# A change to a kernel

A Trainium2 kernel in raw Bass. Each change is traced through the code before it is run; then its result is given, and at the end why.

## The inputs

The reference program's inputs, by name, type and shape:

~~~text
x: float32 [12500, 128]
src: int32 [200000]
dst: int32 [200000]
edge_attr_128: float32 [200000, 128]
edge_attr_13: float32 [200000, 13]
edge_attr_16: float32 [200000, 16]
edge_type_8: int32 [200000]
L0_gnn_W: float32 [128, 128]
L0_gnn_att_src: float32 [128]
L0_gnn_att_dst: float32 [128]
L0_gnn_bias: float32 [128]
L0_gnn_gamma: float32 [128]
L0_gnn_beta: float32 [128]
L1_gnn_W: float32 [128, 128]
L1_gnn_att_src: float32 [4, 32]
L1_gnn_att_dst: float32 [4, 32]
L1_gnn_W_edge: float32 [13, 128]
L1_gnn_att_edge: float32 [4, 32]
L1_gnn_bias: float32 [128]
L1_gnn_ln_gamma: float32 [128]
L1_gnn_ln_beta: float32 [128]
L2_gnn_u: float32 [64, 128]
L2_gnn_W1: float32 [384, 128]
L2_gnn_b1: float32 [128]
L2_gnn_W2: float32 [128, 128]
L2_gnn_b2: float32 [128]
L2_gnn_W3: float32 [128, 128]
L2_gnn_b3: float32 [128]
L3_gnn_W_rel: float32 [8, 128, 128]
L3_gnn_W_self_w: float32 [128, 128]
L3_gnn_W_self_b: float32 [128]
~~~

## The kernel

This version passes the check below. Parts that the changes do not touch are left out, as marked.

~~~python
from typing import Callable
from contextlib import ExitStack
from dataclasses import dataclass
import math
import numpy as np
import concourse.bass as bass
from concourse import mybir
F32 = mybir.dt.float32
I32 = mybir.dt.int32
ALU = mybir.AluOpType
ACT = mybir.ActivationFunctionType
AX = mybir.AxisListType.X
P = 128
D = 128
GC = 16
GK = 8
GS = GC // GK
BIG = 1.0e30
EPS = 1e-5
SLOPE = 0.2
def padded_sizes(n_nodes, n_edges):
    nj = -(-n_nodes // P)
    ec = -(-n_edges // (P * GC)) * GC
    return nj, ec
def chunk_len(ep):
    return min((d for d in range(1, ep + 1) if ep % d == 0), key=lambda d: abs(d - math.sqrt(ep)))
@dataclass
class Programs:
    sync: Callable
    scalar: Callable
    gpsimd: Callable
    vector: Callable
    tensor: Callable
class Signal:
    def __init__(self, sem, base=0):
        self.sem, self.base = sem, base
    def at(self, n):
        return self.sem, self.base + n
class Steps(Signal):
    n = 0
    def up(self):
        self.n += 1
        return self.n
def build(nc, io, n_nodes, n_edges):
    NJ, EC = padded_sizes(n_nodes, n_edges)
# ... lines 46 to 51 stand in the diff
    JB = max(d for d in range(1, 8) if NJ % d == 0)
    NK = NJ // JB
    NREL = io["W_rel"].shape[0]
    EF = io["ea13"].shape[-1]
    HALVES = [(0, min(4, JB))] + ([(4, JB - 4)] if JB > 4 else [])
    NH = len(HALVES)
    def dram(name, shape, dt=F32):
        return nc.dram_tensor(name, list(shape), dt).ap()
    class Layer:
        def __init__(self, name, heads, edge_terms, beside=0):
            self.name = name
            self.H, self.C = heads, D // heads
            self.NW = heads * (self.C + 1)
            self.M0 = self.NW
            self.A0 = self.NW + heads
            self.AE = heads if edge_terms else 0
            self.W = self.A0 + self.AE
            self.WN = self.NW + self.AE
            self.WS = self.W + beside
            self.table = dram(f"table_{name}", [NP, self.W])
            self.sums = dram(f"sums_{name}", [EP + NV + 1, self.WS])
            self.dst_logit = dram(f"dst_logit_{name}", [EP + NP, heads])
            self.node_logit = dram(f"node_logit_{name}", [NP, heads])
    A = Layer("a", 1, False, D)
    B = Layer("b", io["b_att_src"].shape[0], True)
    attr_turned = dram("attr_turned", [P, NK, JB * P])
    normed_b = dram("normed_b", [NP, D])
    table_rel = dram("table_rel", [NP * NREL, D])
    sums_rel = dram("sums_rel", [EP + NV + 1, D])
    keep_row = dram("keep_row", [1, NV])
    cut_row = dram("cut_row", [1, NV])
    dst_float = dram("dst_float", [NCH, CH])
    ctx = ExitStack()
    n_buffers = [0]
    shared = {}
    def sem(name):
        return Signal(ctx.enter_context(nc.semaphore(name)))
    def sem_of(kind, total):
        if kind not in shared:
            shared[kind] = [ctx.enter_context(nc.semaphore(kind)), 0]
        signal = Signal(*shared[kind])
        shared[kind][1] += total
        return signal
    def turns(n, depth, slot):
        return (n - slot + depth - 1) // depth
# ... lines 97 to 102 left out
    ps = ctx.enter_context(nc.psum_tensor("ps", [P, 8, 512], F32))
# ... lines 104 to 107 left out
    dst_first = sb_kept("dst_first", [P, 1], I32)
    keep = sb_kept("keep", [P, EC])
    head_row = sb_kept("head_row", [P, GK], I32)
    sum_row = sb_kept("sum_row", [P, NJ], I32)
    start_row = sb_kept("start_row", [P, NJ], I32)
    has = sb_kept("has", [P, NJ])
    no_edge = sb_kept("no_edge", [P, NJ])
    inv_deg = sb_kept("inv_deg", [P, NJ])
    mean_rs = sb_kept("mean_rs", [P, NJ])
    mean_nb = sb_kept("mean_nb", [P, NJ])
    node_a = sb_kept("node_logit_a", [P, NJ, A.H])
    node_b = sb_kept("node_logit_b", [P, NJ, B.H])
    stats = sb_kept("stats", [P, 2, JB, 6])
    mv = sb_kept("mv", [P, 2, JB, 2])
    std = sb_kept("std", [P, 2, JB])
    until_edges_b = ExitStack()
    sb_edges = buffers(until_edges_b)
    src = sb_edges("src_i", [P, EC], I32)
    cut = sb_edges("cut", [P, EC])
    spread = sb_edges("head_spread", [B.H + 1, B.WN])
    spread_a = sb_edges("head_spread_a", [A.H, A.WN])
    stage_done = sem("stage_done")
    scattered_a, scattered_b = sem("scattered_a"), sem("scattered_b")
    step = Steps(ctx.enter_context(nc.semaphore("vector_step")))
    def finish_stage(e, n):
        e.drain().then_inc(stage_done.sem, 1)
        e.wait_ge(*stage_done.at(4 * n))
    def follow_stage(e, n):
        e.wait_ge(*stage_done.at(4 * n))
    def bc(ap, shape):
        return ap.broadcast_to(shape)
    def over_nodes(ap):
        return bc(ap.unsqueeze(1), [P, JB, D])
    def span(k):
        return slice(k * JB, (k + 1) * JB)
    def chunk(ap, k):
        return ap[:, span(k), :]
    def inside(k):
# ... lines 146 to 173 stand in the diff
        def __init__(self, L, sb, w_dram, att_src, att_dst):
            self.L, self.w_dram, self.att_src, self.att_dst = L, w_dram, att_src, att_dst
            self.w = sb("w_plain", [P, L.H, L.C])
            self.att = sb("att", [P, 2, L.H, L.C])
            self.prod = sb("w_att", [P, 2, L.H, L.C])
            self.ext = sb("w_ext", [P, L.W + L.H])
            self.loaded = sem_of("layer_weights_loaded", 48)
            self.ready = sem_of("layer_weights_ready", 1)
        def load(self, e):
            L = self.L
            e.dma_start(self.w[:, :, :], self.w_dram.rearrange("k (h c) -> k h c", h=L.H)).then_inc(self.loaded.sem, 16)
            for i, att in enumerate((self.att_src, self.att_dst)):
                e.dma_start(self.att[:, i, :, :].rearrange("p h c -> p (h c)"),
                            att.broadcast_to([P, D])).then_inc(self.loaded.sem, 16)
        def extend(self, e, step):
            L, ext = self.L, self.ext
            e.memset(ext[:, :], 0.0).then_inc(step.sem, 1)
            zeroed = step.up()
            e.wait_ge(*self.loaded.at(48))
            for i in range(2):
                e.tensor_tensor(self.prod[:, i, :, :], self.w[:, :, :], self.att[:, i, :, :],
                                ALU.mult).then_inc(step.sem, 1)
                step.up()
            e.wait_ge(*step.at(zeroed))
            e.tensor_copy(ext[:, 0:L.NW].rearrange("p (h c) -> p h c", h=L.H)[:, :, 0:L.C],
                          self.w[:, :, :]).then_inc(step.sem, 1)
            step.up()
            e.wait_ge(*step.at(step.n - 1))
            e.tensor_reduce(ext[:, L.M0:L.M0 + L.H], self.prod[:, 0, :, :], AX, ALU.add).then_inc(step.sem, 1)
            step.up()
            e.wait_ge(*step.at(step.n))
            e.tensor_reduce(ext[:, L.W:L.W + L.H], self.prod[:, 1, :, :], AX, ALU.add).then_inc(self.ready.sem, 1)
    class Table:
        def __init__(self, L, sb, weights, node_l, bias=None):
            self.L, self.weights, self.node_l, self.bias = L, weights, node_l, bias
            self.WX = L.W + L.H
            self.hn = sb("hn", [P, 2, JB, D])
            self.hT = sb("hT", [P, 2, JB * P])
            self.rows = sb("rows", [P, 2, JB, L.W])
            self.varied = sem_of("table_var", NK)
            self.rooted = sem_of("table_root", NK)
            self.scaled = sem_of("table_scale", NK)
            self.normed = sem_of("table_normed", NK)
            self.transposed = sem_of("table_transposed", NK)
            self.turned_v = sem_of("table_turned_vector", NK)
            self.turned_s = sem_of("table_turned_scalar", NK)
            self.projected = sem_of("table_projected", NK)
            self.copied = sem_of("table_copied", NK)
            self.filled = sem_of("table_filled", NK)
            self.stored = [sem_of(f"table_stored{i}", 16 * turns(NK, 2, i)) for i in range(2)]
            self.logits_stored = sem_of("table_logits_stored", 16)
# ... lines 225 to 270 left out
        def s_turn(self, e, k):
# ... lines 272 to 275 left out
            e.activation(self.hT[:, k % 2, i * P:(i + n) * P], ps[:, 1, 0:n * P], ACT.Copy).then_inc(self.turned_s.sem, 1)
# ... lines 277 to 288 left out
        def s_copy(self, e, k):
# ... lines 290 to 293 left out
            for i in range(0, JB, 3):
                n = min(3, JB - i)
                at = ps[:, 2 + i // 3, 0:n * WX].rearrange("p (n w) -> p n w", w=WX)
                e.activation(self.rows[:, k % 2, i:i + n, :], at[:, :, 0:L.W], ACT.Copy)
                done = e.activation(self.node_l[:, k * JB + i:k * JB + i + n, :], at[:, :, L.W:WX], ACT.Copy)
            done.then_inc(self.copied.sem, 1)
        def v_fill(self, e, k):
            L = self.L
            one = self.rows[:, k % 2, :, 0:L.NW].rearrange("p j (h c) -> p j h c", h=L.H)[:, :, :, L.C]
            e.wait_ge(*self.copied.at(k + 1))
            e.memset(one, 1.0).then_inc(self.filled.sem, 1)
        def v_rows(self, e, k):
# ... lines 306 to 314 left out
            for i, n, at in parts:
                done = e.tensor_tensor(self.rows[:, k % 2, i:i + n, :], at[:, :, 0:L.W],
                                       bc(self.bias[:, :].unsqueeze(1), [P, n, L.W]), ALU.add)
            done.then_inc(self.filled.sem, 1)
        def q_store(self, e, k):
            e.wait_ge(*self.filled.at(k + 1))
            e.dma_start(self.L.table.rearrange("(p j) w -> p j w", j=NJ)[:, span(k), :],
                        self.rows[:, k % 2, :, :]).then_inc(self.stored[k % 2].sem, 16)
# ... lines 323 to 330 left out
    def graph_stage(local):
# ... lines 332 to 380 left out
        def sync(e):
# ... lines 382 to 394 left out
            for sums in (A.sums, B.sums, sums_rel):
                width = sums.shape[1]
                e.dma_start(sums[EP + NV:EP + NV + 1, :], zero[0:1, 0:width]).then_inc(zero_stored.sem, 16)
# ... lines 398 to 446 left out
        def vector(e):
# ... lines 448 to 484 left out
            def edge_places():
                then(e.memset(keep[:, 0:1], 0.0))
                t = then(e.tensor_tensor(keep[:, 1:EC], dst_f[:, 1:EC], dst_f[:, 0:EC - 1], ALU.is_equal))
                yield
                e.wait_ge(*step.at(t))
                then(e.tensor_scalar(cut[:, :], keep[:, :], BIG, -BIG, ALU.mult, ALU.add))
# ... lines 491 to 494 left out
                e.tensor_tensor(keep_all[:, :], prev_f[:, :], strands(dst_f[:, :], NC - 1), ALU.is_equal
# ... lines 496 to 500 left out
                by_strand = [P, GK, NC]
                t = then(e.tensor_tensor(tmp_e[:, :].rearrange("p (k c) -> p k c", c=NC),
                                         dst_f[:, :].rearrange("p (k c) -> p k c", c=NC),
                                         bc(strands(dst_f[:, :], 0).unsqueeze(2), by_strand), ALU.is_equal))
                e.wait_ge(*step.at(t))
                t = then(e.tensor_reduce(hc[:, :], tmp_e[:, :].rearrange("p (k c) -> p k c", c=NC), AX, ALU.add))
                e.wait_ge(*step.at(t))
                t = then(e.tensor_scalar(hc[:, :], hc[:, :], -1.0, float(NV), ALU.add, ALU.mult))
# ... lines 509 to 570 left out
            t = then(e.tensor_scalar(s2[:, :], s1[:, :], 1.0 / NC, None, ALU.mult))
# ... lines 572 to 578 left out
            t = then(e.scalar_tensor_tensor(s3[:, :], s2[:, :], float(-NC), s1[:, :], ALU.mult, ALU.add))
            e.wait_ge(*step.at(t))
            then(e.tensor_scalar(s6[:, :], s3[:, :], float(NC), None, ALU.is_ge))
# ... lines 582 to 587 left out
            t = then(e.tensor_scalar(s3[:, :], s2[:, :], float(NC), None, ALU.mult))
# ... lines 589 to 593 left out
            t = then(e.scalar_tensor_tensor(s1[:, :], s1[:, :], float(NV), s2[:, :], ALU.mult, ALU.add))
# ... lines 595 to 599 left out
            t = then(e.scalar_tensor_tensor(s2[:, :], s2[:, :], -float(EP + NV), s1[:, :], ALU.add, ALU.add))
# ... lines 601 to 603 left out
            t = then(e.tensor_scalar(s2[:, :], s2[:, :], float(EP + NV), None, ALU.add))
# ... lines 605 to 615 left out
    class Expand:
        def __init__(self, L, sb, dst_l, scattered):
            self.L, self.dst_l, self.scattered = L, dst_l, scattered
            self.at_first = sb("first_logit", [P, L.H])
            self.loaded = sem_of("dst_logits_loaded", 16)
            self.first = sem_of("first_logit", 16)
            self.keep_near = sem_of("keep_near", 1)
            self.near = ps[:, 0:4, :].rearrange("p b v -> p (b v)")[:, 0:EC]
            self.spread = ps[:, 4:8, :].rearrange("p b v -> p (b v)")[:, 0:EC]
# ... lines 625 to 632 left out
        def s_near(self, e):
            e.activation(self.near, keep[:, :], ACT.Copy).then_inc(self.keep_near.sem, 1)
# ... lines 635 to 676 left out
    def expand_b_stage(expand, edge_logit):
        terms_summed = sem("edge_terms_summed")
        def vector(e):
            expand.v_spread(e, edge_logit)
            for ap in (keep[:, :], expand.near):
# ... lines 682 to 700 left out
    class Crossing:
        def __init__(self, kind, tail, state, decay, head, banks, state_free, decay_free):
            self.tail, self.state, self.decay, self.head = tail, state, decay, head
            self.first, self.second = banks
            self.state_free, self.decay_free = state_free, decay_free
            self.row_loaded = sem_of(f"{kind}_row_loaded", 16)
            self.for_tensor = sem_of(f"{kind}_for_tensor", 1)
            self.by_tensor = sem_of(f"{kind}_by_tensor", 2)
            self.added = sem_of(f"{kind}_row_ready", 1)
        def q_load(self, e):
            for signal in self.decay_free:
                e.wait_ge(*signal)
            e.dma_start(self.decay[:, 0:NV], keep_row.broadcast_to([P, NV])).then_inc(self.row_loaded.sem, 16)
# ... lines 714 to 718 left out
        def t_return(self, e):
            e.wait_ge(*self.for_tensor.at(1))
            before = by_strand(self.state[:, 0:NV])
# ... lines 722 to 725 left out
        def v_copy(self, e):
# ... lines 727 to 731 left out
            e.tensor_copy(in_order(self.state[:, 1:NV + 1]), blocks(ps[:, self.first:self.first + NB, :])
                          ).then_inc(step.sem, 1)
            self.copied = step.up()
        def v_scan(self, e):
            state = self.state[:, 1:NV + 1]
            e.wait_ge(*self.row_loaded.at(16))
            e.wait_ge(*step.at(self.copied))
            e.tensor_tensor_scan(state, self.decay[:, 0:NV], state, 0.0, ALU.mult, ALU.add).then_inc(self.for_tensor.sem, 1)
# ... lines 740 to 743 left out
    class SoftmaxCrossing:
        def __init__(self, L, sb, spread, tail, state, state2, decay, xs, head, free, beside=None):
            self.L, self.spread, self.tail = L, spread, tail
            self.state, self.state2, self.decay, self.xs, self.head, self.free = state, state2, decay, xs, head, free
            self.rest, self.beside = L.WN - P, beside
            self.m = sb("border_max", [P, 2, GK, L.H])
            self.ex = sb("border_ex", [P, 2, GK, L.H])
            self.mx = sb("border_mx", [P, GK, L.H])
            self.row_loaded = sem_of("cross_row_loaded", 32 if L.AE else 16)
            self.head_fetched = sem_of("cross_head_fetched", 16 * GK)
            self.row_stored = sem_of("cross_row_stored", 16)
            self.for_tensor = sem_of("cross_for_tensor", 3)
            self.by_tensor = sem_of("cross_by_tensor", 6)
            self.for_exp = sem_of("cross_for_exp", 3)
            self.by_exp = sem_of("cross_by_exp", 3)
            self.by_scalar = sem_of("cross_by_scalar", 2)
            self.row_ready = sem_of("cross_row_ready", 1)
        def q_load(self, e):
# ... lines 762 to 764 left out
            e.dma_start(self.decay[0:H, 0:NV], cut_row.broadcast_to([H, NV])).then_inc(self.row_loaded.sem, 16)
            if self.L.AE:
                e.dma_start(self.decay[H:H + 1, 0:NV], keep_row).then_inc(self.row_loaded.sem, 16)
        def p_head(self, e):
            for signal in self.free["head"]:
                e.wait_ge(*signal)
            for k in range(GK):
                e.indirect_dma_start(out=self.head[:, k, :], out_offset=None, in_=self.L.sums[0:EP, :],
                                     in_offset=bass.IndirectOffsetOnAxis(ap=head_row[:, k:k + 1], axis=0)
                                     ).then_inc(self.head_fetched.sem, 16)
        def q_row(self, e):
# ... lines 776 to 778 left out
            e.dma_start(border_rows(self.L.sums), self.head[:, :, :]).then_inc(self.row_stored.sem, 16)
            e.wait_ge(*self.row_stored.at(16))
        def scalar(self, e):
            H, WN, rest = self.L.H, self.L.WN, self.rest
            e.wait_ge(*self.for_exp.at(1))
            e.activation(self.decay[0:H, 0:NV], self.decay[0:H, 0:NV], ACT.Exp).then_inc(self.by_exp.sem, 1)
# ... lines 785 to 787 left out
            e.activation(in_order(self.state2[0:rest, 1:NV + 1]), blocks(ps[0:rest, 0:NB, :]), ACT.Copy
# ... lines 789 to 793 left out
            e.activation(self.xs[:, 0:3 * whole, :].rearrange("p (b t) w -> p b (t w)", t=3), ps[:, 5:5 + whole, 0:3 * WN],
                         ACT.Copy)
            e.activation(self.xs[:, 3 * whole:GK, :].rearrange("p t w -> p (t w)"),
                         ps[:, 5 + whole, 0:(GK - 3 * whole) * WN], ACT.Copy).then_inc(self.by_scalar.sem, 1)
        def tensor(self, e):
            L, H, WN, rest = self.L, self.L.H, self.L.WN, self.rest
            M0, terms = L.M0, L.H + (1 if L.AE else 0)
            def decays(bank, columns, n):
                for i in range(NB):
                    done = e.matmul(ps[0:n, bank + i, :], self.spread[0:terms, columns],
# ... lines 804 to 810 left out
            for i in range(2):
                run = by_strand(self.state2[0:H, i:NV + i])
# ... lines 813 to 829 left out
            before = by_strand(self.state[:, 0:NV])
# ... lines 831 to 833 left out
            before = by_strand(self.state2[0:rest, 0:NV])
# ... lines 835 to 840 left out
        def vector(self, e):
# ... lines 842 to 857 left out
            t = then(e.tensor_copy(in_order(state2[0:H, 1:NV + 1]), blocks(ps[0:H, 0:NB, :])))
            e.wait_ge(*self.row_loaded.at(32 if L.AE else 16))
            e.wait_ge(*step.at(t))
            e.tensor_tensor_scan(state2[0:H, 1:NV + 1], decay[0:H, 0:NV], state2[0:H, 1:NV + 1], -BIG, ALU.add,
                                 ALU.max).then_inc(self.for_tensor.sem, 1)
            e.wait_ge(*self.for_tensor.at(1))
            t = then(e.tensor_tensor(decay[0:H, 0:NV], decay[0:H, 0:NV], state2[0:H, 0:NV], ALU.add))
            e.wait_ge(*step.at(t))
            e.tensor_tensor(decay[0:H, 0:NV], decay[0:H, 0:NV], state2[0:H, 1:NV + 1], ALU.subtract
# ... lines 867 to 880 left out
            t = then(e.tensor_copy(in_order(state[:, 1:NV + 1]), blocks(ps[:, 6:6 + NB, :])))
            e.wait_ge(*step.at(t))
            then(e.tensor_tensor_scan(state[:, 1:NV + 1], ps[:, 2:2 + NB, :].rearrange("d b v -> d (b v)"),
                                      state[:, 1:NV + 1], 0.0, ALU.mult, ALU.add))
            e.wait_ge(*self.by_tensor.at(5))
            e.wait_ge(*self.by_scalar.at(1))
            e.tensor_tensor_scan(state2[0:rest, 1:NV + 1], ps[0:rest, 4:4 + NB, :].rearrange("d b v -> d (b v)"),
                                 state2[0:rest, 1:NV + 1], 0.0, ALU.mult, ALU.add).then_inc(self.for_tensor.sem, 1)
# ... lines 889 to 905 left out
    def attention_edges(L, sb, dst_l, edge_logit, first, attr=None, feat_dram=None, proj=None):
        H, C, NW, M0 = L.H, L.C, L.NW, L.M0
        NS = 6 if attr is None else 5
        last = (NG - 1) % NS
        rows = sb("edge_rows", [P, NS, GC, L.WS])
        z = sb("z", [P, 2, GS, GK, H])
        wd = sb("weight_decay", [P, 2, 2, GC, H])
        old = ps[:, 0:3, :].rearrange("p b v -> p (b v)")[:, 0:GK * NW].rearrange("p (k w) -> p k w", k=GK)
        factors = ps[:, 7, 0:2 * GC * H].rearrange("p (i c h) -> p i c h", i=2, c=GC)
        stored = [sem_of(f"edges_stored{i}", 16 * turns(NG, NS, i)) for i in range(NS)]
        exped = sem_of("edges_exped", NG + GS - 1)
        for_exp = sem_of("edges_for_exp", NG + GS - 1)
        summed = sem_of("edges_summed", NG)
        gathers = Gathers(NS)
        def parts(g):
            return [(0, GS)] if g < NG - 1 else [(t, t + 1) for t in range(GS)]
        def spare(i):
            s = (NG - NS + i) % NS
            return rows[:, s, :, :].rearrange("p k w -> p (k w)"), [stored[s].at(16 * turns(NG, NS, s))]
# ... lines 925 to 927 left out
        tail = rows[:, last, GC - GK:GC, :]
        beside = None
        if attr is not None:
            attrs = rows[:, :, :, L.W:L.WS]
            old_attr = ps[:, 5:7, :].rearrange("p b (t d) -> p (b t) d", d=D)
            keep_now = ps[:, 3, 0:GC].rearrange("p (t k) -> p t k", t=GS)
# ... lines 934 to 936 left out
            beside = Crossing("beside", tail[:, :, L.W:L.WS], xs[:, GK * L.WN:GK * L.WN + NV + 1], decay[:, NV:2 * NV],
                              heads_of_strands[:, :, L.W:L.WS], (5, 0), xs_free, decay_free)
        crossing = SoftmaxCrossing(L, sb, spread if L.AE else spread_a, tail, states[:, 0:NV + 1],
                                   states[:, NV + 1:2 * NV + 2], decay,
# ... lines 941 to 943 left out
        if feat_dram is not None:
            feats = sb("feats", [P, 2, GC, EF])
            prod = sb("feat_prod", [P, GC, B.H, EF])
# ... lines 947 to 949 left out
        def gpsimd(e):
            for g in range(NG):
# ... lines 952 to 955 left out
                for i in range(GC):
                    at = natural(g, i)
                    e.indirect_dma_start(
                        out=rows[:, s, i, 0:L.W], out_offset=None, in_=L.table,
                        in_offset=bass.IndirectOffsetOnAxis(ap=src[:, at:at + 1], axis=0)
                    ).then_inc(gathers.landed(g, i).sem, 16)
                    if g == 0 and i == GC // 2:
# ... lines 963 to 966 left out
        def sync(e):
# ... lines 968 to 979 left out
            for g in range(NG):
# ... lines 981 to 991 left out
                e.dma_start(sum_rows(L.sums, g), rows[:, g % NS, :, :].rearrange("p (t k) w -> p t (k w)", t=GS)
# ... lines 993 to 996 left out
        def scalar(e):
            for g in range(NG):
                R = rows[:, g % NS, :, :]
                at = wd[:, g % 2, :, :, :]
                if attr is not None:
                    if g >= 1:
                        e.wait_ge(*attr_summed.at(g))
                    e.activation(keep_now, group_columns(keep[:, :], g), ACT.Copy).then_inc(keep_copied.sem, 1)
# ... lines 1005 to 1008 left out
                if L.AE:
                    e.activation(R[:, :, L.A0:L.W].rearrange("p (t k) h -> p t k h", t=GS),
                                 group_columns_of_heads(edge_logit[:, :, :], g), ACT.Copy).then_inc(terms_copied.sem, 1)
            crossing.scalar(e)
        def vector(e):
# ... lines 1014 to 1018 left out
            def steps(ap):
                return ap.rearrange("p (t k) w -> p t k w", t=GS)
            def before(g, t):
                g, t = (g, t - 1) if t else (g - 1, GS - 1)
                return steps(rows[:, g % NS, :, :])[:, t, :, :]
            def attr_times(g, t):
# ... lines 1025 to 1028 left out
                elif attr_step:
# ... lines 1030 to 1034 left out
            def attr_plus(g, t):
                if g == 0 and t == 0:
                    return
                now = steps(rows[:, g % NS, :, :])[:, t, :, L.W:L.WS]
                e.wait_ge(*step.at(attr_step[-1]))
                done = e.tensor_tensor(now, now, old_attr, ALU.add)
                if t == GS - 1:
                    done.then_inc(attr_summed.sem, 1)
                else:
                    attr_step.append(then(done))
            def join(g, t):
                if g == 0 and t == 0:
                    return
                now = steps(rows[:, g % NS, :, :])[:, t, :, 0:NW]
                if t == 0:
                    e.wait_ge(*summed.at(g))
                elif join_step:
                    e.wait_ge(*step.at(join_step[-1]))
                decay_now = factors[:, 1, t * GK:(t + 1) * GK, :]
                done = then(e.tensor_tensor(heads(old), heads(before(g, t)), bc(decay_now.unsqueeze(3), [P, GK, H, C + 1]),
                                            ALU.mult))
                e.wait_ge(*step.at(done))
                done = e.tensor_tensor(now, now, old, ALU.add)
                if t == GS - 1:
                    done.then_inc(summed.sem, 1)
                else:
                    join_step.append(then(done))
            attr_step, join_step = [], []
            if feat_dram is not None:
                then(e.tensor_copy(proj_near, proj[:, :, :]))
                e.wait_ge(*step.at(step.n))
            for g in range(NG):
                b = g % 2
                R = rows[:, g % NS, :, :]
                maxima = steps(R)[:, :, :, M0:M0 + H]
                early = attr is not None and g < NG - 1
                decay_log = wd[:, b, 1, :, :].rearrange("p (t k) h -> p t k h", t=GS)
                weight_log = wd[:, b, 0, :, :].rearrange("p (t k) h -> p t k h", t=GS)
                logit = group_columns_of_heads(dst_l[:, :, :], g)
                if attr is not None and g == NG - 1:
                    for t in range(GS):
                        attr_times(g, t)
                        attr_plus(g, t)
                    beside.v_copy(e)
# ... lines 1079 to 1085 stand in the diff
                    if early:
                        attr_times(g, 0)
                    e.wait_ge(*step.at(t_logit))
                    t_logit = then(e.scalar_tensor_tensor(z[:, b, ts, :, :], z[:, b, ts, :, :], SLOPE, z[:, b, ts, :, :],
                                                          ALU.mult, ALU.max))
                    for t in range(first, end):
                        if g == 0 and t == 0:
                            t_cut = then(e.memset(decay_log[:, 0, :, :], -BIG))
                        else:
                            t_cut = then(e.tensor_tensor(decay_log[:, t, :, :], before(g, t)[:, :, M0:M0 + H],
                                                         bc(strands(cut[:, :], g * GS + t).unsqueeze(2), [P, GK, H]),
                                                         ALU.add))
                        if early and t == 0:
                            attr_plus(g, 0)
                        e.wait_ge(*step.at(max(t_cut, t_logit)))
                        t_logit = then(e.tensor_tensor(maxima[:, t, :, :], decay_log[:, t, :, :], z[:, b, t, :, :], ALU.max))
                        if early and t == 0:
                            attr_times(g, 1)
                        e.wait_ge(*step.at(t_logit))
                    then(e.tensor_tensor(weight_log[:, ts, :, :], z[:, b, ts, :, :], maxima[:, ts, :, :], ALU.subtract))
                    e.tensor_tensor(decay_log[:, ts, :, :], decay_log[:, ts, :, :], maxima[:, ts, :, :], ALU.subtract
                                    ).then_inc(for_exp.sem, 1)
                    if early:
                        attr_plus(g, 1)
                    if feat_dram is not None and part == 0:
                        e.wait_ge(*feats_loaded[b].at(16 * (g // 2 + 1)))
                        t_feats = then(e.tensor_tensor(prod[:, :, :, :], bc(feats[:, b, :, :].unsqueeze(2), [P, GC, B.H, EF]),
                                                       bc(proj_near.unsqueeze(1), [P, GC, B.H, EF]), ALU.mult))
                    e.wait_ge(*exped.at(g + part + 1))
                    cols = slice(first * GK, end * GK)
                    weights = factors[:, 0, cols, :]
                    now = heads(R)[:, cols, :, :]
                    t_weight = then(e.tensor_tensor(now, now, bc(weights.unsqueeze(3), [P, (end - first) * GK, H, C + 1]),
                                                    ALU.mult))
                    join_step.append(t_weight)
                    if feat_dram is not None and part == 0:
                        e.wait_ge(*step.at(t_feats))
                        for t in range(GS):
# ... lines 1124 to 1140 left out
    class NodeSums:
        def __init__(self, name, sb, sums, W, depth=2):
            self.sums, self.depth = sums, depth
            self.buf = sb(name, [P, depth, JB, W])
            self.fetched = [sem_of(f"{name}_fetched{i}", 16 * JB * turns(NK, depth, i)) for i in range(depth)]
        def p_fetch(self, e, k):
            for b in range(JB):
                j = k * JB + b
                e.indirect_dma_start(out=self.buf[:, k % self.depth, b, :], out_offset=None, in_=self.sums,
# ... lines 1150 to 1153 left out
    class AttentionNodes:
        def __init__(self, L, sb, node_l, out_of, near=None):
            H = L.H
            self.near = near
            self.L, self.node_l, self.out_of = L, node_l, out_of
            self.sums = NodeSums("node_sums", sb, L.sums, L.WS)
            self.own = sb("own_rows", [P, 2, JB, L.W])
            self.z = sb("self_logit", [P, 2, JB, H])
            self.ex = sb("self_ex", [P, 2, 2, JB, H])
            self.mx = sb("self_max", [P, 2, JB, H])
            self.den = sb("den", [P, 2, JB, H])
            self.own_loaded = [sem_of(f"own_loaded{i}", 16 * turns(NK, 2, i)) for i in range(2)]
            self.for_exp = sem_of("self_for_exp", NK)
            self.exped = sem_of("self_exped", NK)
            self.joined = sem_of("joined", NK)
        def p_fetch(self, e, k):
            if k >= 2:
                e.wait_ge(*self.joined.at(k - 1))
            self.sums.p_fetch(e, k)
# ... lines 1173 to 1177 left out
        def v_logit(self, e, k, step):
# ... lines 1179 to 1183 left out
            zz, R, m = self.z[:, s, :, :], self.sums.buf[:, s, :, :], self.mx[:, s, :, :]
# ... lines 1185 to 1187 left out
            self.sums.wait(e, k)
# ... lines 1189 to 1204 left out
        def v_join(self, e, k, step):
# ... lines 1206 to 1213 left out
            a, b, den = heads(self.sums.buf[:, s, :, :]), heads(self.own[:, s, :, :]), self.den[:, s, :, :]
# ... lines 1215 to 1244 left out
    def nodes_a_stage(local):
# ... lines 1246 to 1293 left out
        def scalar(e):
            def turn_attr(k):
# ... lines 1296 to 1299 left out
                e.activation(attr_T[:, k % 2, i * P:(i + n) * P], ps[:, 3, 0:n * P], ACT.Copy).then_inc(turned_as.sem, 1)
# ... lines 1301 to 1413 left out
        def tensor(e):
# ... lines 1415 to 1420 left out
            for k in range(NK + 1):
                if inside(k):
                    nodes.sums.wait(e, k)
# ... lines 1424 to 1426 left out
                    for b in range(JB):
                        i = e.transpose(ps[:, 2 + b // 4, (b % 4) * P:(b % 4 + 1) * P],
                                        nodes.sums.buf[:, k % 2, b, A.W:A.WS], ident[:, :])
# ... lines 1430 to 1449 left out
    class Norm:
        def __init__(self, name, sb):
            self.mv, self.std = sb(f"{name}_mv", [P, 2, JB, 2]), sb(f"{name}_std", [P, 2, JB])
            self.rs, self.nb = sb(f"{name}_rs", [P, 2, JB]), sb(f"{name}_nb", [P, 2, JB])
            self.varied = sem_of(f"{name}_var", NK)
            self.rooted = sem_of(f"{name}_root", NK)
            self.scaled = sem_of(f"{name}_scale", NK)
            self.normed = sem_of(f"{name}_normed", NK)
# ... lines 1458 to 1489 left out
    def nodes_b_stage(local, own_part):
# ... lines 1491 to 1572 left out
        def scalar(e):
# ... lines 1574 to 1581 left out
            def turn(k, transposed, turned, out, bank):
                i, n = HALVES[1]
                e.wait_ge(*transposed.at(k + 1))
                e.activation(out[:, i * P:(i + n) * P], ps[:, bank, 0:n * P], ACT.Copy).then_inc(turned.sem, 1)
# ... lines 1586 to 1590 left out
            def relation(k, b):
# ... lines 1592 to 1595 left out
                e.activation(rel[:, j % NSR, :, :].rearrange("p (h r) d -> p h (r d)", h=2),
                             ps[:, 4 + 2 * (j % 2):6 + 2 * (j % 2), :], ACT.Copy).then_inc(rel_copied_s.sem, 1)
# ... lines 1598 to 1742 left out
                        e.matmul(ps[:, 2 + h, 0:n * P].rearrange("p (n d) -> p n d", d=D), ones[0:1, :],
                                 bc(par[0:1, 2, :].unsqueeze(1), [1, n, D]), start=True, stop=False)
                        for m in range(n):
                            done = e.matmul(ps[:, 2 + h, m * P:(m + 1) * P], mid2[:, (a + m) * P:(a + m + 1) * P],
                                            w3[:, :], start=False, stop=m == n - 1)
                    done.then_inc(product_3.sem, 1)
                if inside(i - 3):
                    relation(i - 3, 2)
                    relation(i - 3, 3)
                    relation(i - 3, 4)
                    relation(i - 3, 5)
                if inside(i - 1):
                    k = i - 1
                    if k >= 1:
                        e.wait_ge(*out_ready.at(k))
                    e.wait_ge(*norm2.normed.at(k + 1))
                    turn(2, hn2[:, k % 2, :, :]).then_inc(h2_transposed.sem, 1)
                if inside(i - 3):
                    relation(i - 3, 6)
                if inside(i - 2):
                    e.wait_ge(*norm3.normed.at(i - 1))
                    turn(0, hn3[:, :, :]).then_inc(h3_transposed.sem, 1)
                if inside(i - 1):
                    k = i - 1
                    for ready in (h2_turned_v, h2_turned_s):
                        e.wait_ge(*ready.at(k + 1))
                    e.wait_ge(*attr_loaded[k % 2].at(16 * (k // 2 + 1)))
                    product(2, [(w1[:, 0, :], hT2[:, k % 2, :]), (w1[:, 1, :], aT[:, k % 2, :])]).then_inc(product_1.sem, 1)
                if inside(i - 2):
                    relation(i - 2, 0)
                if inside(i - 1):
                    if i - 1 >= 1:
                        for ready in (h3_turned_v, h3_turned_s):
                            e.wait_ge(*ready.at(i - 1))
                    e.wait_ge(*hidden_1.at(i))
                    product(0, [(w2[:, :], mid1)]).then_inc(product_2.sem, 1)
                if inside(i - 2):
                    relation(i - 2, 1)
# ... lines 1781 to 1787 stand in the diff
        stored = [sem_of(f"edges_stored{i}", 16 * turns(NG, NS, i)) for i in range(NS)]
        self_loaded = sem("self_loaded")
# ... lines 1790 to 1796 stand in the diff
        row_stored = sem_of("cross_row_stored", 16)
        own_blocks = list(range(0, NJ, 4))
        old = ps[:, 0:2, :].rearrange("p b (t d) -> p (b t) d", d=D)
        keep_copied = sem_of("keep_copied", NG)
        def gpsimd(e):
            for g in range(NG):
                s = g % NS
                if g >= NS:
# ... lines 1805 to 1811 stand in the diff
                    ).then_inc(gathers.landed(g, i).sem, 16)
            for g in range(NG - NS, NG):
                e.wait_ge(*stored[g % NS].at(16 * (g // NS + 1)))
            for k in range(GK):
                e.indirect_dma_start(out=crossing.head[:, k, :], out_offset=None, in_=sums_rel[0:EP, :],
                                     in_offset=bass.IndirectOffsetOnAxis(ap=head_row[:, k:k + 1], axis=0)
                                     ).then_inc(head_fetched.sem, 16)
        def sync(e):
# ... lines 1820 to 1826 stand in the diff
            e.wait_ge(*crossing.added.at(1))
            e.dma_start(border_rows(sums_rel), crossing.head).then_inc(row_stored.sem, 16)
            e.wait_ge(*row_stored.at(16))
        def scalar(e):
            e.dma_start(w_self[:, :], io["d_self_wT"]).then_inc(self_loaded.sem, 16)
            e.dma_start(b_self[:, :], io["d_self_b"].broadcast_to([P, D])).then_inc(self_loaded.sem, 16)
# ... lines 1833 to 1839 stand in the diff
            for i, j0 in enumerate(own_blocks):
                if i >= 2:
                    e.wait_ge(*own_added.at(i - 1))
                for j in range(j0, min(j0 + 4, NJ)):
                    done = e.matmul(ps[:, 6 + i % 2, (j - j0) * P:(j - j0 + 1) * P], own_part[:, j, :], w_self[:, :],
                                    start=True, stop=True)
                done.then_inc(own_product.sem, 1)
            e.wait_ge(*summed.at(NG))
            crossing.t_turn(e)
            crossing.t_return(e)
        def vector(e):
            def steps(g):
                return rows[:, g % NS, :, :].rearrange("p (t k) w -> p t k w", t=GS)
            e.wait_ge(*self_loaded.at(32))
            for g in range(NG):
                s = g % NS
                for t in range(GS):
                    if g == 0 and t == 0:
                        continue
                    before = steps(g)[:, t - 1, :, :] if t else steps(g - 1)[:, GS - 1, :, :]
                    if t == 0:
                        e.wait_ge(*summed.at(g))
                        e.wait_ge(*keep_copied.at(g + 1))
                    elif g:
                        e.wait_ge(*step.at(step.n))
                    else:
                        e.wait_ge(*keep_copied.at(1))
                        gathers.wait(e, 0)
                    keep_now = bc(ps[:, 4 + g % 2, t * GK:(t + 1) * GK].unsqueeze(2), [P, GK, D])
                    e.tensor_tensor(old, before, keep_now, ALU.mult).then_inc(step.sem, 1)
                    done = step.up()
                    if t == 0 and g <= len(own_blocks):
                        j0 = own_blocks[g - 1]
                        n = min(4, NJ - j0)
                        e.wait_ge(*own_product.at(g))
                        e.tensor_tensor(own_part[:, j0:j0 + n, :],
# ... lines 1876 to 1883 stand in the diff
                    if t == GS - 1:
                        i.then_inc(summed.sem, 1)
                    else:
                        i.then_inc(step.sem, 1)
                        step.up()
            crossing.v_copy(e)
            crossing.v_scan(e)
            e.wait_ge(*head_fetched.at(16 * GK))
            crossing.v_add(e)
        return Programs(sync, scalar, gpsimd, vector, tensor)
    def nodes_rel_stage(local, own_part):
        sb = buffers(local)
        sums = NodeSums("node_sums", sb, sums_rel, D, 3)
        out_ready = sem("out_ready")
        out_stored = [sem_of(f"out_stored{i}", 16 * turns(NK, 3, i)) for i in range(3)]
        def gpsimd(e):
            for k in range(NK):
                if k >= 3:
                    e.wait_ge(*out_stored[k % 3].at(16 * (k // 3)))
                sums.p_fetch(e, k)
        def vector(e):
            def then(i):
                i.then_inc(step.sem, 1)
                return step.up()
            inv_near = ps[:, 2, 0:NJ]
            mean = ps[:, 0:2, :].rearrange("p b v -> p (b v)")[:, 0:JB * D].rearrange("p (j d) -> p j d", d=D)
            t = then(e.tensor_copy(inv_near, inv_deg[:, :]))
            e.wait_ge(*step.at(t))
            for k in range(NK):
                r = sums.buf[:, k % 3, :, :]
                sums.wait(e, k)
                if k >= 1:
                    e.wait_ge(*out_ready.at(k))
                t = then(e.tensor_tensor(mean, r, bc(inv_near[:, span(k)].unsqueeze(2), [P, JB, D]), ALU.mult))
                e.wait_ge(*step.at(t))
                t = then(e.tensor_tensor(mean, chunk(own_part, k), mean, ALU.add))
                e.wait_ge(*step.at(t))
                e.scalar_tensor_tensor(r, mean, 0.0, chunk(x, k), ALU.max, ALU.add).then_inc(out_ready.sem, 1)
        def sync(e):
            for k in range(NK):
                e.wait_ge(*out_ready.at(k + 1))
                e.dma_start(chunk(io["out"].rearrange("(p j) d -> p j d", j=NJ), k), sums.buf[:, k % 3, :, :]
# ... lines 1926 to 2042 left out
def kernel(**inputs):
# ... lines 2044 to 2049 left out
    def padded(v, rows, fill=0):
        return np.concatenate([v, np.full((rows - v.shape[0],) + v.shape[1:], fill, v.dtype)])
# ... lines 2052 to 2055 left out
    def by_group(v):
        return v.reshape(P, GK, ec // GC, GS, -1).transpose(0, 2, 3, 1, 4).reshape(P, ec // GC, GC, -1)
# ... lines 2058 to 2099 left out
~~~

## The check

Each version is built for the chip and then run in the instruction-level simulator with its race detector on. The run must end, and the outputs must be finite and agree with the reference within bounds. A version can fail by a data race, a semaphore race, a deadlock, NaN or inf, wrong values, a read of memory that it has not written, or a refusal by the build. The simulator fills memory that was never written with NaN and refuses most reads of bytes that still belong to an earlier tile.

## Change 1, to the kernel above

~~~diff
--- before.py
+++ after.py
@@ -46,6 +46,9 @@
     NP, EP = P * NJ, P * EC
     NG = EC // GC
     NC = NG * GS
+    GS_REL = 2 * GS if NC % (2 * GS) == 0 else GS
+    NG_REL = NC // GS_REL
+    GC_REL = GS_REL * GK
     NV = P * GK
     CH = chunk_len(EP)
     NCH = EP // CH
@@ -146,28 +149,29 @@
         return 0 <= k < NK
     def strands(ap, c):
         return ap.rearrange("p (k c) -> p k c", c=NC)[:, :, c]
-    def group_columns(ap, g):
-        return ap.rearrange("p (k c) -> p c k", c=NC)[:, g * GS:(g + 1) * GS, :]
+    def group_columns(ap, g, gs=GS):
+        return ap.rearrange("p (k c) -> p c k", c=NC)[:, g * gs:(g + 1) * gs, :]
     def group_columns_of_heads(ap, g):
         return ap.rearrange("p (k c) h -> p c k h", c=NC)[:, g * GS:(g + 1) * GS, :, :]
-    def natural(g, i):
-        return i % GK * NC + g * GS + i // GK
+    def natural(g, i, gs=GS):
+        return i % GK * NC + g * gs + i // GK
     class Gathers:
-        def __init__(self, NS):
-            self.NS = NS
-            self.first_half = sem_of("edges_first_half", 16 * GK)
-            self.slot = [sem_of(f"edges_gathered{i}", self.total(max(g for g in range(NG) if g % NS == i)))
+        def __init__(self, NS, gs=GS):
+            self.NS, self.columns, self.groups = NS, gs * GK, NC // gs
+            self.early = self.columns - GK
+            self.first_part = sem_of("edges_first_part", 16 * self.early)
+            self.slot = [sem_of(f"edges_gathered{i}", self.total(max(g for g in range(self.groups) if g % NS == i)))
                          for i in range(NS)]
         def total(self, g):
-            return 16 * GC * (g // self.NS + 1) - (16 * GK if g == NG - 1 else 0)
+            return 16 * self.columns * (g // self.NS + 1) - (16 * self.early if g == self.groups - 1 else 0)
         def landed(self, g, i):
-            return self.first_half if g == NG - 1 and i < GK else self.slot[g % self.NS]
-        def wait_half(self, e):
-            e.wait_ge(*self.first_half.at(16 * GK))
+            return self.first_part if g == self.groups - 1 and i < self.early else self.slot[g % self.NS]
+        def wait_first(self, e):
+            e.wait_ge(*self.first_part.at(16 * self.early))
         def wait(self, e, g):
             e.wait_ge(*self.slot[g % self.NS].at(self.total(g)))
-    def sum_rows(sums, g):
-        return sums[g * GS * NV:(g + 1) * GS * NV, :].rearrange("(t p k) w -> p t (k w)", p=P, k=GK)
+    def sum_rows(sums, g, gs=GS):
+        return sums[g * gs * NV:(g + 1) * gs * NV, :].rearrange("(t p k) w -> p t (k w)", p=P, k=GK)
     def border_rows(sums):
         return sums[EP:EP + NV, :].rearrange("(p k) w -> p k w", k=GK)
     class Weights:
@@ -1079,7 +1083,7 @@
                 for part, (first, end) in enumerate(parts(g)):
                     ts = slice(first, end)
                     if g == NG - 1 and part == 0:
-                        gathers.wait_half(e)
+                        gathers.wait_first(e)
                     else:
                         gathers.wait(e, g)
                     t_logit = then(e.tensor_tensor(z[:, b, ts, :, :], maxima[:, ts, :, :], logit[:, ts, :, :], ALU.add))
@@ -1781,7 +1785,7 @@
         return Programs(sync, scalar, gpsimd, vector, tensor)
     def edges_rel_stage(local, own_part):
         sb = buffers(local)
-        NS = 6
+        NS, GS, NG, GC = 4, GS_REL, NG_REL, GC_REL
         rows = sb("edge_rows", [P, NS, GC, D])
         w_self = sb("w_self", [P, D])
         b_self = sb("b_self", [P, D])
@@ -1790,7 +1794,7 @@
         own_product = sem("own_product")
         own_added = sem("own_added")
         summed = sem_of("edges_summed", NG)
-        gathers = Gathers(NS)
+        gathers = Gathers(NS, GS)
         crossing = Crossing("cross", rows[:, (NG - 1) % NS, GC - GK:GC, :], sb("border_state", [P, NV + 1])[:, :],
                             sb("border_keep", [P, NV])[:, :], sb("border_head", [P, GK, D])[:, :, :], (0, 4), [], [])
         head_fetched = sem_of("cross_head_fetched", 16 * GK)
@@ -1805,7 +1809,7 @@
                     e.wait_ge(*stored[s].at(16 * (g // NS)))
                     e.wait_ge(*summed.at(g - NS + 2))
                 for i in range(GC):
-                    at = natural(g, i)
+                    at = natural(g, i, GS)
                     e.indirect_dma_start(
                         out=rows[:, s, i, :], out_offset=None, in_=table_rel,
                         in_offset=bass.IndirectOffsetOnAxis(ap=rel_row[:, at:at + 1], axis=0)
@@ -1820,7 +1824,7 @@
             crossing.q_load(e)
             for g in range(NG):
                 e.wait_ge(*summed.at(g + 1))
-                e.dma_start(sum_rows(sums_rel, g), rows[:, g % NS, :, :].rearrange("p (t k) w -> p t (k w)", t=GS)
+                e.dma_start(sum_rows(sums_rel, g, GS), rows[:, g % NS, :, :].rearrange("p (t k) w -> p t (k w)", t=GS)
                             ).then_inc(stored[g % NS].sem, 16)
             for g in range(NG - NS, NG):
                 e.wait_ge(*stored[g % NS].at(16 * (g // NS + 1)))
@@ -1833,7 +1837,7 @@
             for g in range(NG):
                 if g >= 2:
                     e.wait_ge(*summed.at(g - 1))
-                e.activation(ps[:, 4 + g % 2, 0:GC].rearrange("p (t k) -> p t k", t=GS), group_columns(keep[:, :], g), ACT.Copy
+                e.activation(ps[:, 4 + g % 2, 0:GC].rearrange("p (t k) -> p t k", t=GS), group_columns(keep[:, :], g, GS), ACT.Copy
                              ).then_inc(keep_copied.sem, 1)
         def tensor(e):
             e.wait_ge(*self_loaded.at(32))
@@ -1876,8 +1880,8 @@
                                         ps[:, 6 + (g - 1) % 2, 0:n * P].rearrange("p (n d) -> p n d", d=D),
                                         bc(b_self[:, :].unsqueeze(1), [P, n, D]), ALU.add).then_inc(own_added.sem, 1)
                     if t == 0 and g == NG - 1:
-                        gathers.wait_half(e)
-                    elif t == 0 or g == NG - 1:
+                        gathers.wait_first(e)
+                    elif t == (GS - 1 if g == NG - 1 else 0):
                         gathers.wait(e, g)
                     e.wait_ge(*step.at(done))
                     i = e.tensor_tensor(steps(g)[:, t, :, :], steps(g)[:, t, :, :], old, ALU.add)
~~~

### Trace

1. Hunks in order.
 - Constants: new `GS_REL`, `NG_REL` and `GC_REL`. With GK = 8 and GS = 2, GS_REL is 4 when NC % 4 == 0, otherwise 2.
 - `group_columns`, `natural` and `sum_rows` gain a `gs` argument. `Gathers` gains `gs`, `columns`, `groups` and `early`, and its semaphore is renamed `edges_first_part`.
 - `attention_edges`: `wait_half` becomes `wait_first`.
 - `edges_rel_stage`: `NS, GS, NG, GC = 4, GS_REL, NG_REL, GC_REL`. This resizes `rows`, `edges_stored` and `edges_summed` and moves the tail slice.
 - `Gathers(NS, GS)`, `natural(g, i, GS)`, `sum_rows(sums_rel, g, GS)` and `group_columns(keep[:, :], g, GS)` pass the new size.
 - Vector loop: the last group's waits change to `wait_first` at t = 0 and the full wait at t = GS - 1.

2. Name scope. Do the local `GS, NG, GC` get read before assignment? The assignment is the second line of `edges_rel_stage`, after `sb = buffers(local)`, so the inner functions see the new values. `GS_REL` and its fellows are set in `build` after NC. The helpers' default `gs=GS` is taken in `build`, where GS is the module's 2. Closed.

3. `Gathers` in the attention stages, gs = 2. `columns` = 16, `early` = 8, `groups` = NC // 2 = NG. `total` of the last group subtracts 16 * 8, and `landed` sends i < 8 to `first_part`. These are the old numbers, so the attention stages are unaffected.

4. `Gathers` in the rel stage, gs = 4. `columns` = 32, `early` = 24. In the last group, i = 0..23 increment `first_part` to 384 and i = 24..31 put 128 into the slot. `total` = 512 * (q + 1) - 384 = 512 * q + 128, which matches. Steps t = 0, 1, 2 of the last group need columns 0..23, covered by `wait_first` at t = 0. Step t = 3 needs 24..31, covered by `elif t == (GS - 1 if g == NG - 1 else 0)`. `sem_of` adds totals to the base per stage, and each total equals the increments issued. Closed.

5. Index order. `natural(g, i, 4)` = i % 8 * NC + 4g + i // 8. Columns for t are i = 8t..8t+7, matching `steps(g)` with `(t k)`. `group_columns` takes strand columns 4g..4g+3 in c, k order, so keep lands at `t * GK + k`. `sum_rows` covers rows 4g * NV onward, the same overall row c * NV + p * 8 + k as before. Values agree with readers of `sums_rel`.

6. Slot reuse with NS = 4. At g = 4 the gather queue waits `stored[0]` at 16 and `summed.at(2)`. Slot 0 is last read at t = 0 of group 1, which is done when `summed` is 2. At a middle g = 9: `stored[1]` at 32 and `summed` at 7, so groups 0..6 are done; slot 1 held group 5, last read in group 6. The drains over `range(NG - NS, NG)` hold for NG_REL of at least 4. Closed under that size.

7. PSUM. `old` uses banks 0 and 1 with 8 * 128 fp32 values, unchanged because one step is still 8 strands. The keep copy takes 32 fp32 in bank 4 or 5. Its rewrite for g waits `summed.at(g - 1)`, so group g - 2 is finished. The own products alternate banks 6 and 7. The vector engine reads the keep bank of group g after `keep_copied.at(g + 1)`, while the scalar engine may write the other bank. No collision appears here.

8. The vector loop by hand, GS = 4, group 0.
 - t = 0: `continue`.
 - t = 1: `before` = step 0 of the same slot. `t == 0` is false, `elif g` is false, so `else` waits `keep_copied.at(1)` and `gathers.wait(e, 0)`. The multiply writes `old`, increments `step`, and is waited through `step.at(done)`. The add writes rows step 1. Because t is not 3, `i.then_inc(step.sem, 1)` and `step.up()` follow.
 - t = 2: `before` = `steps(0)[:, 1]`, exactly what the add at t = 1 writes. Which branch is taken? g is still 0, so `elif g:` with `e.wait_ge(*step.at(step.n))` is skipped and `else` runs again. Both its waits are already satisfied.
 - The multiply at t = 2 therefore has no wait on the add at t = 1. It reads rows step 1 while that add may not have landed, and it overwrites `old` in banks 0 and 1, which that add reads.

9. Does anything else order that pair? The block `if t == 0 and g <= len(own_blocks)` is skipped, as are the gather waits at t = 2. The later `e.wait_ge(*step.at(done))` stands after the multiply. Both instructions run on the vector engine, and the Trainium skill states on its VectorE page that the pipeline drain does not make a same-engine read-after-write safe: a following op saw stale tail columns when no semaphore stood between. At t = 3 the same branch leaves the add at t = 2 unwaited. In the old code GS = 2, so group 0 had only t = 1 and the `else` branch never met an earlier add. For g >= 1, t = 1..3 take `elif g` and wait, so only group 0 is exposed.

10. Condition on size. This needs GS_REL = 4, that is NC % 4 == 0, that is an even original NG. The check's sizes are not worked out here. With an odd NG the stage keeps GS = 2 and only NS shrinks, and then group 0 is safe.

11. Own blocks. They are added at t = 0 for g = 1..NG_REL - 1, so ceil(NJ / 4) must not exceed NG_REL - 1. Halving NG tightens this, and a shortfall would leave nodes without `own_part` or leave the tensor engine waiting on `own_added`. NJ is not worked out here, so this stays open. `rows` grows from 49152 to 65536 bytes per partition; the stage's total cannot be formed from printed lines.

12. Weighing. The missing wait in group 0 is certain on every schedule once GS_REL is 4, and the race detector meets it at the start of the stage, before any late own-block shortfall could matter. The chief doubt is an odd NG that disables the enlargement. The forecast is a data race between the add at t = 1 and the multiply at t = 2 of group 0.

Verdict before the run: it fails with a data race (chance of passing: 10 in 100).

### Result

The version failed with a data race.

~~~text
RaceCondition: Single-core race (core 0)
READ(edge_rows_137) without proper synchronization with prior op WRITE(edge_rows_137) which is DVE instruction #5639, but this READ is only synchronized with DVE instructions through #5638.
Prior Instruction I-31024 : DVE TensorTensor wait:S[vector_step]>=4346 out=[dt.float32@edge_rows_137_set+1024:[[16384, 128], [1, 1024]]] in=[dt.float32@edge_rows_137_set+1024:[[16384, 128], [1, 1024]], dt.float32@ps_set:[[4096, 128], [1, 1024]]] op=AluOpType.add  update:S[vector_step]++1
Current Instruction I-31027 : DVE TensorTensor wait:S[edges_gathered0]>=9984 out=[dt.float32@ps_set:[[4096, 128], [1, 1024]]] in=[dt.float32@edge_rows_137_set+1024:[[16384, 128], [1, 1024]], dt.float32@ps_set+2064:[[4096, 128], [1, 8], [0, 128]]] op=AluOpType.mult  update:S[vector_step]++1
~~~

## Trying a fix

Step 8 found it: I-31024 is group 0's add at t = 1, DVE #5639, and I-31027 the multiply at t = 2, waiting only on edges_gathered0 and covered through #5638. Every group 0 multiply past t = 1 needs the wait on `step.n`.

~~~diff
--- before.py
+++ after.py
@@ -1865,5 +1865,5 @@
                         e.wait_ge(*summed.at(g))
                         e.wait_ge(*keep_copied.at(g + 1))
-                    elif g:
+                    elif g or t > 1:
                         e.wait_ge(*step.at(step.n))
                     else:
~~~

At t = 2 and t = 3 of group 0, `step.n` is the preceding add's increment, already issued, so no deadlock arises. The `t = 1` branch keeps its keep and gather waits, which cover later steps. No count or space changes. The remaining doubt is step 11: too few rel groups for the own blocks would leave `own_part` incomplete or stall the tensor engine. The gather counts suggest roughly fifty rel groups, so this is unlikely. Chance of passing: 88 in 100.

The patched version passed the check.

The run confirms that the added wait cures the fault at the tested sizes; the patched version was not run on a chip. It adds an order only at t = 2 and t = 3 of group 0, where each multiply needs the add before it, and keeps all of the change. The forecast's "roughly fifty rel groups" is an inference that leans on left-out lines, and the run prints no group count.

## Why change 1 failed

What protected these lines was GS = 2: group 0 had only t = 1. The rule comes from the message and the Trainium skill's VectorE page: the pipeline drain after each op does not make a same-engine read-after-write safe. That page measured a tail and a scalar. Here the read trails by a whole 1024-element step, so harm on a chip is unclear (not run).

The trace in hindsight. Steps 8 and 9 decided it, and they hold. The result settles step 10's condition: the printed row of 16384 elements is 4 slots * 32 columns * 128, so GS_REL is 4. Step 11 rested on NJ, which it did not work out, and on a space total that could not be formed. The patched version keeps the same own-block loop and the same `rows` size and passed, so neither a shortfall of own blocks nor lack of space arises at the tested sizes. Step 6's limit of at least 4 groups was likewise not broken there.

To carry over. When a change raises the trip count of an inner loop, walk the first outer trip again: a branch written for one inner step may now follow a write that it never waits for, and same-engine order on VectorE does not replace that wait.
